# A change to a kernel

A Trainium2 kernel in Tile for eight cores. Each change is traced through the code before it is run; then its result is given, and at the end why.

## The inputs

From the reference program:

~~~python
kernel_name = 'mk_rec_standalone_d1_rec_r8_928428'
~~~

The reference program's inputs, by name, type and shape, before any split over the cores:

~~~text
r_strength: bfloat16 [512, 4, 4]
r_x: bfloat16 [512, 256]
L0_rec_er_W1: bfloat16 [256, 256]
L0_rec_er_b1: bfloat16 [256]
L0_rec_er_g1: bfloat16 [256]
L0_rec_er_be1: bfloat16 [256]
L0_rec_er_W2: bfloat16 [2048, 256]
L0_rec_er_b2: bfloat16 [2048]
L0_rec_ei_W1: bfloat16 [256, 256]
L0_rec_ei_b1: bfloat16 [256]
L0_rec_ei_g1: bfloat16 [256]
L0_rec_ei_be1: bfloat16 [256]
L0_rec_ei_W2: bfloat16 [2048, 256]
L0_rec_ei_b2: bfloat16 [2048]
L0_rec_Wq_r: bfloat16 [512, 512]
L0_rec_bq_r: bfloat16 [512]
L0_rec_Wq_i: bfloat16 [512, 512]
L0_rec_bq_i: bfloat16 [512]
L0_rec_Wk_r: bfloat16 [512, 512]
L0_rec_bk_r: bfloat16 [512]
L0_rec_Wk_i: bfloat16 [512, 512]
L0_rec_bk_i: bfloat16 [512]
L0_rec_Wv_r: bfloat16 [512, 512]
L0_rec_bv_r: bfloat16 [512]
L0_rec_Wv_i: bfloat16 [512, 512]
L0_rec_bv_i: bfloat16 [512]
L0_rec_Wo_r: bfloat16 [512, 512]
L0_rec_bo_r: bfloat16 [512]
L0_rec_Wo_i: bfloat16 [512, 512]
L0_rec_bo_i: bfloat16 [512]
L0_rec_int_Wr: bfloat16 [4, 512, 512]
L0_rec_int_Wi: bfloat16 [4, 512, 512]
L0_rec_meas_Mr: bfloat16 [512, 512]
L0_rec_meas_Mi: bfloat16 [512, 512]
L0_rec_post_W: bfloat16 [512, 512]
L0_rec_post_b: bfloat16 [512]
L0_rec_post_g: bfloat16 [512]
L0_rec_post_be: bfloat16 [512]
~~~

## The kernel

This version passes the check below.

~~~python
import numpy as np
import ml_dtypes
from concourse import mybir
from concourse.kernels.custom_comms.mesh import tile_mesh_allgather_device
AF = mybir.ActivationFunctionType
OP = mybir.AluOpType
AX = mybir.AxisListType
ET = mybir.EngineType
BF = mybir.dt.bfloat16
F32 = mybir.dt.float32
ALL = ("core_a", "core_b", "hbm")
P = "L0_rec_"
TINY = 2.0 ** -60
LNEXP = "natural_log_exp_and_others"
def input_shard_spec():
    return {"r_x": (ALL, None), "r_strength": (ALL, None, None)}
def _ap(t):
    return t[tuple(slice(None) for _ in t.shape)]
def _consts():
    c = np.zeros((128, 424), np.float32)
    p = np.arange(128)
    c[p, p] = 1.0
    for m in range(64):
        c[m + 64, 128 + m] = 1.0
        c[m, 128 + 64 + m] = -1.0
    c[p, 256 + p % 32] = 1.0
    c[p, 288 + p % 8] = 1.0
    c[p, 296 + p % 64] = 1.0
    c[p, 360 + p % 64] = -1.0
    return c.astype(ml_dtypes.bfloat16)
def kernel(tc, ins, outs):
    with tc.manual_schedule(engines={ET.PE, ET.Activation, ET.DVE, ET.SP, ET.Pool}):
        _body(tc, ins, outs)
SEGS = ((0, 2, 256), (1, 4, 128), (3, 4, 128))
QS = ((0, 0, slice(0, 256, 2)), (0, 128, slice(256, 512, 2)), (1, 0, slice(1, 512, 4)), (2, 0, slice(3, 512, 4)))
def _body(tc, ins, outs):
    nc = tc.nc
    I = lambda n: _ap(ins[P + n])
    cdram = nc.inline_tensor(_consts(), "kconsts")
    with tc.sbuf_pool(name="w", bufs=1) as wp, tc.sbuf_pool(name="k", bufs=2) as kp, \
            tc.psum_pool(name="ps", bufs=8) as pp:
        def bank(dt=F32, n=512):
            return pp.tile([128, n], dt, name="bank", tag="bank")
        mm = nc.tensor.matmul
        V, A_, G = nc.vector, nc.scalar, nc.gpsimd
        rowt = wp.tile([1, 2, 256], BF, name="rowt")
        one1 = wp.tile([1, 64], BF, name="one1")
        V.memset(one1[:], 1.0)
        browA = wp.tile([128, 128], BF, name="browA")
        V.memset(browA[:], 0.0)
        zero = wp.tile([128, 512], BF, name="zero")
        V.memset(zero[:], 0.0)
        browB = wp.tile([128, 128], BF, name="browB")
        V.memset(browB[:], 0.0)
        cst = wp.tile([128, 424], BF, name="cst")
        ident = cst[:, 0:128]
        perm = cst[:, 128:256]
        msk = cst[:, 288:296]
        d64 = cst[:, 296:360]
        xn = wp.tile([64, 256], BF, name="xn")
        w1n = wp.tile([128, 2, 2, 256], BF, name="w1n")
        a128 = lambda n: I(n).rearrange("(a b) -> a b", b=128)
        a64 = lambda n: I(n).rearrange("(a b) -> a b", b=64)
        w2T = wp.tile([128, 2, 2, 2048], BF, name="w2T")
        w2n = wp.tile([128, 2, 16, 256], BF, name="w2n")
        G.dma_start(out=cst[:], in_=cdram[:, :])
        nc.sync.dma_start(out=xn[:], in_=_ap(ins["r_x"]))
        A_.dma_start(out=w1n[:, 0], in_=I("er_W1").rearrange("(c p) k -> p c k", p=128))
        nc.sync.dma_start(out=w1n[:, 1], in_=I("ei_W1").rearrange("(c p) k -> p c k", p=128))
        for r, t in enumerate(("er", "ei")):
            G.dma_start(out=rowt[:, r], in_=I(t + "_b1").unsqueeze(0))
        for r, t in enumerate(("er", "ei")):
            for g in range(4):
                nc.sync.dma_start(out=w2n[:, r, 4 * g:4 * g + 4],
                                  in_=I(t + "_W2")[512 * g:512 * g + 512].rearrange("(c p) k -> p c k", p=128))
        for r, t in enumerate(("er", "ei")):
            (A_ if r == 0 else G).dma_start(out=browA[2 * r:2 * r + 2, :], in_=a128(t + "_g1"))
            (A_ if r == 0 else G).dma_start(out=browA[4 + 2 * r:6 + 2 * r, :], in_=a128(t + "_be1"))
        for r, t in enumerate(("er", "ei")):
            (A_ if r == 0 else G).dma_start(out=browA[32 + 16 * r:48 + 16 * r, :], in_=a128(t + "_b2"))
        A_.preload_act_table(AF.Gelu)
        st = wp.tile([128, 2, 4], BF, name="st")
        pbt = wp.tile([128, 3, 256], BF, name="pbt")
        BD = wp.tile([128, 8, 2, 128], BF, name="BD")
        def late_loads():
            for o, nm in ((0, "bq"), (8, "bk")):
                for r, t in enumerate(("_r", "_i")):
                    G.dma_start(out=browB[o:o + 8, 64 * r:64 * r + 64], in_=a64(nm + t))
            for o, nm in ((16, "bv"), (24, "bo")):
                for r, t in enumerate(("_r", "_i")):
                    G.dma_start(out=browB[o + 4 * r:o + 4 * r + 4, :], in_=a128(nm + t))
            G.memset(BD[:], 0.0)
        def later_loads():
            for i in range(2):
                G.dma_start(out=st[64 * i:64 * i + 64],
                            in_=_ap(ins["r_strength"]).rearrange("b (s i) j -> i b s j", i=2)[i])
            for k, t in enumerate(("post_b", "post_g", "post_be")):
                for o in range(2):
                    G.dma_start(out=pbt[64 * o:64 * o + 64, k],
                                in_=I(t)[256 * o:256 * o + 256].unsqueeze(0).broadcast_to([64, 256]))
        wq = {}
        for nm in ("Wq", "Wk", "Wv", "Wo"):
            wq[nm] = wp.tile([128, 2, 4, 512], BF, name=nm)
            for r, t in enumerate(("_r", "_i")):
                nc.sync.dma_start_transpose(out=wq[nm][:, r], in_=I(nm + t))
        iw = []
        for s, (e0, es, w) in enumerate(SEGS):
            iw.append([wp.tile([128, 4, 4, w], BF, name=f"iw{s}{k}") for k in range(2)])
            for k, t in enumerate(("int_Wr", "int_Wi")):
                nc.sync.dma_start_transpose(out=iw[s][k][:].rearrange("p c n e -> p c (n e)"),
                                            in_=I(t).rearrange("n e k -> (n e) k")[e0::es])
        mw = wp.tile([128, 2, 4, 512], BF, name="mw")
        for r, t in enumerate(("meas_Mr", "meas_Mi")):
            nc.sync.dma_start_transpose(out=mw[:, r], in_=I(t))
        pw = wp.tile([128, 4, 512], BF, name="pw")
        nc.sync.dma_start_transpose(out=pw[:], in_=I("post_W"))
        onec = wp.tile([128, 1], BF, name="onec")
        V.memset(onec[:], 1.0)
        e8 = wp.tile([128, 1], F32, name="e8")
        V.memset(e8[:], 1e-8)
        l8 = wp.tile([128, 1], F32, name="l8")
        V.memset(l8[:], float(np.log(0.125)))
        nh = wp.tile([128, 1], F32, name="nh")
        V.memset(nh[:], -0.5)
        epsc = wp.tile([128, 2], F32, name="epsc")
        V.memset(epsc[:, 0:1], 0.0)
        V.memset(epsc[:, 1:2], 256 * 1e-5)
        tny = wp.tile([128, 1], F32, name="tny")
        V.memset(tny[:], TINY)
        def warm(n, w=512):
            wb = bank()
            for _ in range(n):
                mm(wb[:, 0:w], lhsT=zero[:, 0:128], rhs=zero[:, 0:w], start=True, stop=True)
        def rsqrt_pool(out, in_, eps, sgn=None):
            t = kp.tile([128, 1], F32, name="rsq")
            if sgn is None:
                V.tensor_scalar(t[:], in_, eps, None, OP.add)
            else:
                V.tensor_scalar(t[:], in_, sgn, eps, OP.mult, OP.add)
            G.tensor_tensor(out, t[:], nh[:], OP.pow)
        warm(8)
        tb = bank(BF, 1024)
        for c in range(2):
            nc.tensor.transpose(tb[:, 64 * c:64 * c + 64], xn[:, 128 * c:128 * c + 128], ident[0:64, 0:64])
        xT = wp.tile([128, 2, 64], BF, name="xT")
        V.tensor_copy(xT[:].rearrange("p a b -> p (a b)"), tb[:, 0:128])
        w1T = wp.tile([128, 2, 2, 256], BF, name="w1T")
        for r in range(2):
            tw = bank(BF, 1024)
            for k in range(2):
                for c in range(2):
                    nc.tensor.transpose(tw[:, 256 * k + 128 * c:256 * k + 128 * c + 128],
                                        w1n[:, r, c, 128 * k:128 * k + 128], ident)
            (V.tensor_copy if r == 0 else A_.copy)(w1T[:, r].rearrange("p a b -> p (a b)"), tw[:, 0:512])
        hp = bank()
        for r in range(2):
            o = hp[64 * r:64 * r + 64, 0:256]
            mm(o, lhsT=one1[:], rhs=rowt[:, r], start=True, stop=False)
            for k in range(2):
                mm(o, lhsT=xT[:, k, :], rhs=w1T[:, r, k, :], start=False, stop=(k == 1))
        bs = kp.tile([128, 6], F32, name="bs")
        mv = kp.tile([128, 2], F32, name="mv")
        V.bn_stats(bs[:], hp[:, 0:256])
        V.bn_aggr(mv[:], bs[:])
        rst = kp.tile([128, 1], F32, name="rst")
        rsqrt_pool(rst[:], mv[:, 1:2], 1e-5)
        late_loads()
        def w2t(r, g, eng):
            tw = bank(BF, 1024)
            for k in range(2):
                for c in range(4):
                    nc.tensor.transpose(tw[:, 512 * k + 128 * c:512 * k + 128 * c + 128],
                                        w2n[:, r, 4 * g + c, 128 * k:128 * k + 128], ident)
            eng(w2T[:, r, :, 512 * g:512 * g + 512], tw[:].rearrange("p (k m) -> p k m", k=2))
        w2t(0, 0, A_.copy)
        w2t(0, 1, V.tensor_copy)
        bps = bank(BF, 1024)
        nc.tensor.transpose(bps[:, 0:128], browA[:], ident)
        bcA = wp.tile([128, 8], F32, name="bcA")
        V.tensor_copy(bcA[:], bps[:, 0:8])
        xh = wp.tile([128, 256], BF, name="xh")
        V.tensor_scalar(xh[:], hp[:, 0:256], mv[:, 0:1], rst[:], OP.subtract, OP.mult)
        w2t(0, 2, A_.copy)
        w2t(0, 3, V.tensor_copy)
        tp = bank(BF, 1024)
        for c in range(2):
            nc.tensor.transpose(tp[:, 128 * c:128 * c + 128], xh[:, 128 * c:128 * c + 128], ident)
        hT = wp.tile([128, 2, 2, 64], BF, name="hT")
        for r in range(2):
            for c in range(2):
                A_.activation(hT[:, r, c, :], tp[:, 128 * c + 64 * r:128 * c + 64 * r + 64], AF.Gelu,
                              bias=bcA[:, 4 + 2 * r + c:5 + 2 * r + c], scale=bcA[:, 2 * r + c:2 * r + c + 1])
        A_.preload_act_table_set(LNEXP)
        sT = wp.tile([128, 2, 4, 256], BF, name="sT")
        def sproj(r):
            sps = [bank(), bank()]
            for hb in range(2):
                for cc in range(2):
                    a = 32 + 16 * r + 2 * hb + cc
                    sel = ident[:, a:a + 13:4].unsqueeze(1).unsqueeze(3).broadcast_to([128, 8, 4, 8])
                    mm(sps[hb][:, 256 * cc:256 * cc + 256], lhsT=browA[:], rhs=sel, start=(cc == 0), stop=False,
                       skip_group_check=True)
            for hb in range(2):
                ps = sps[hb]
                for cc in range(2):
                    ch = 2 * hb + cc
                    for n in range(4):
                        o = ps[:, 256 * cc:256 * cc + 256].rearrange("p (g n b) -> p n g b", g=8, n=4)[:, n]
                        m0 = n * 512 + ch * 128
                        for k in range(2):
                            mm(o, lhsT=w2T[:, r, k, m0:m0 + 128], rhs=hT[:, r, k, :], start=False,
                               stop=(k == 1), skip_group_check=True)
                dst = sT[:, r, 2 * hb:2 * hb + 2, :].rearrange("p a b -> p (a b)")
                (A_.copy if hb == 0 else V.tensor_copy)(dst, ps[:])
        w2t(1, 0, V.tensor_copy)
        w2t(1, 1, V.tensor_copy)
        sproj(0)
        w2t(1, 2, A_.copy)
        w2t(1, 3, V.tensor_copy)
        sproj(1)
        bpb = bank(BF, 1024)
        nc.tensor.transpose(bpb[:, 0:128], browB[:], ident)
        bcB = wp.tile([128, 32], F32, name="bcB")
        V.tensor_copy(bcB[:], bpb[:, 0:32])
        later_loads()
        S = wp.tile([128, 2, 2, 128], BF, name="S")
        G.tensor_tensor(S[:].rearrange("p a c (j b) -> p (a c j) b", b=64),
                        st[:].rearrange("p a j -> p (a j)").unsqueeze(2).broadcast_to([128, 8, 64]),
                        d64.unsqueeze(1).broadcast_to([128, 8, 64]), OP.mult)
        avg = wp.tile([128, 2, 64], F32, name="avg")
        G.tensor_scalar(avg[:], d64.unsqueeze(1).broadcast_to([128, 2, 64]), 1.0 / 512, None, OP.mult)
        qT = wp.tile([128, 8, 256], BF, name="qT")
        qP = wp.tile([128, 8, 256], BF, name="qP")
        kT = wp.tile([128, 8, 256], BF, name="kT")
        vv = wp.tile([128, 2, 2, 512], BF, name="vv")
        def proj(nm, dst, bo, hp_, eng):
            ps = bank()
            for q in range(2):
                h = 2 * hp_ + q
                for k in range(4):
                    for r in range(2):
                        mm(ps[64 * r:64 * r + 64, 256 * q:256 * q + 256], lhsT=wq[nm][:, r, k, 64 * h:64 * h + 64],
                           rhs=sT[:, r, k, :], start=(k == 0), stop=(k == 3))
            if eng == 0:
                for q in range(2):
                    h = 2 * hp_ + q
                    A_.activation(dst[:, h, :], ps[:, 256 * q:256 * q + 256], AF.Identity, bias=bcB[:, bo + h:bo + h + 1])
            else:
                V.tensor_tensor(dst[:, 2 * hp_:2 * hp_ + 2, :], ps[:].rearrange("p (a b) -> p a b", a=2),
                                bcB[:, bo + 2 * hp_:bo + 2 * hp_ + 2].unsqueeze(2).broadcast_to([128, 2, 256]), OP.add)
            return ps
        def qproj(hp_):
            ps = proj("Wq", qT, 0, hp_, 0)
            hs = slice(2 * hp_, 2 * hp_ + 2)
            v = ps[:].rearrange("p (a b) -> p a b", a=2)
            bias = bcB[:, hs].unsqueeze(2).broadcast_to([128, 2, 256])
            V.tensor_tensor(qP[0:64, hs, :], v[64:128], bias[64:128], OP.add)
            V.scalar_tensor_tensor(qP[64:128, hs, :], v[0:64], -1.0, bias[0:64], OP.mult, OP.subtract)
        def scores(hc):
            sc = bank()
            for a in range(2):
                lq = (qT, qP)[a]
                for hh in range(4):
                    h = 4 * hc + hh
                    for t in range(2):
                        c0 = 256 * a + 32 * (2 * hh + t)
                        for j in range(4):
                            g = 128 * t + 32 * j
                            mm(sc[32 * j:32 * j + 32, c0:c0 + 32],
                               lhsT=lq[:, h, g:g + 32], rhs=kT[:, h, g:g + 32], start=True, stop=True)
            return sc
        def softmax_ops(hc, sc):
            red = kp.tile([128, 64], F32, name="red")
            tm = kp.tile([128, 64, 8], F32, name="tm")
            m2 = kp.tile([128, 32], F32, name="m2")
            mg = kp.tile([128, 8, 4], F32, name="mg")
            mx = kp.tile([128, 8], F32, name="mx")
            sm = kp.tile([128, 8], F32, name="sm")
            wt = kp.tile([128, 8, 4], BF, name="wt")
            we = kp.tile([128, 8, 32], BF, name="we")
            wT = kp.tile([128, 8, 32], BF, name="wT")
            def bd(j, eng):
                o = BD[32 * j:32 * j + 32, 4 * hc:4 * hc + 4, :, 32 * j:32 * j + 32].rearrange("p h t f -> p (h t) f")
                eng(o, wT[32 * j:32 * j + 32])
            return dict(
                tm=lambda: V.tensor_tensor(tm[:], sc[:].rearrange("p (g b) -> p g b", b=8),
                                           msk.unsqueeze(1).broadcast_to([128, 64, 8]), OP.mult),
                red=lambda: V.tensor_reduce(red[:], tm[:], AX.X, OP.add),
                sq=lambda: V.tensor_tensor(red[:], red[:], red[:], OP.mult),
                m2=lambda: V.tensor_tensor(m2[:], red[:, 0:32], red[:, 32:64], OP.add),
                ln=lambda: A_.activation(m2[:], m2[:], AF.Ln, bias=e8[:]),
                mag=lambda: A_.activation(mg[:].rearrange("p a b -> p (a b)"), m2[:], AF.Exp, bias=l8[:], scale=0.5),
                mx=lambda: V.tensor_reduce(mx[:], mg[:], AX.X, OP.max),
                sub=lambda: V.tensor_tensor(mg[:], mg[:], mx[:].unsqueeze(2).broadcast_to([128, 8, 4]), OP.subtract),
                exp=lambda: A_.activation(mg[:], mg[:], AF.Exp),
                sum=lambda: V.tensor_reduce(sm[:], mg[:], AX.X, OP.add),
                rec=lambda: V.reciprocal(sm[:], sm[:]),
                wt=lambda: V.tensor_tensor(wt[:], mg[:], sm[:].unsqueeze(2).broadcast_to([128, 8, 4]), OP.mult),
                we=lambda: V.tensor_tensor(we[:].rearrange("p a (b c) -> p (a b) c", c=8),
                                           wt[:].rearrange("p a b -> p (a b)").unsqueeze(2).broadcast_to([128, 32, 8]),
                                           msk.unsqueeze(1).broadcast_to([128, 32, 8]), OP.mult),
                tr=lambda: V.transpose(wT[:].rearrange("p a b -> p (a b)"), we[:].rearrange("p a b -> p (a b)")),
                bd0=lambda: [bd(j, V.tensor_copy) for j in range(2)],
                bd1=lambda: [bd(j, V.tensor_copy) for j in range(2, 4)],
                bdm=lambda: [bd(j, e) for j, e in enumerate((V.tensor_copy, V.tensor_copy, A_.copy, G.tensor_copy))],
            )
        def steps(ops, names):
            for n in names.split():
                ops[n]()
        def vproj(t, r, eng):
            ps = bank()
            for k in range(4):
                mm(ps[:], lhsT=sT[:, r, k, 128 * t:128 * t + 128], rhs=wq["Wv"][:, r, k, :], start=(k == 0), stop=(k == 3))
            (A_.copy if eng == 0 else V.tensor_copy)(vv[:, t, r, :], ps[:])
        oT = [wp.tile([128, 4, 256], BF, name=f"oT{r}") for r in range(2)]
        def attn_out(hc):
            obs = {}
            for r in (1, 0):
                for cc in range(2):
                    ob = obs[r, cc] = bank()
                    for t in range(2):
                        for par in range(2):
                            h = 4 * hc + 2 * cc + par
                            mm(ob[64 * par:64 * par + 64, 128 * t:128 * t + 128],
                               lhsT=vv[:, t, r, 64 * h:64 * h + 64], rhs=BD[:, h, t, :], start=True, stop=True)
            return obs
        def out_evac(hc, r, cc, ob, eng):
            b = bcB[:, 16 + 4 * r + 2 * hc + cc:17 + 4 * r + 2 * hc + cc]
            if eng == 0:
                A_.activation(oT[r][:, 2 * hc + cc, :], ob[:, 0:256], AF.Identity, bias=b)
            else:
                V.tensor_scalar(oT[r][:, 2 * hc + cc, :], ob[:, 0:256], b, None, OP.add)
        aT = [wp.tile([128, 4, 4, 2, 32], BF, name=f"aT{r}") for r in range(3)]
        wops = {}
        def wo(hc, r):
            for ep in range(2):
                if hc == 0:
                    wops[r, ep] = bank()
                ps = wops[r, ep]
                for e2 in range(2):
                    ec = 2 * ep + e2
                    o = ps[:, 256 * e2:256 * e2 + 256].rearrange("p (n g f) -> p g n f", n=4, g=8)
                    for c in (2 * hc, 2 * hc + 1):
                        mm(o, lhsT=wq["Wo"][:, r, c, 128 * ec:128 * ec + 128], rhs=oT[r][:, c, :],
                           start=(c == 0 and e2 == 0), stop=(c == 3), skip_group_check=True)
                if hc == 1:
                    b0 = 24 + 4 * r + 2 * ep
                    dst = aT[r][:, 2 * ep:2 * ep + 2].rearrange("p e n t f -> p e (n t f)")
                    if ep == 0:
                        for e2 in range(2):
                            A_.activation(dst[:, e2], ps[:, 256 * e2:256 * e2 + 256], AF.Identity,
                                          bias=bcB[:, b0 + e2:b0 + e2 + 1])
                    else:
                        V.tensor_tensor(dst, ps[:].rearrange("p (e f) -> p e f", e=2),
                                        bcB[:, b0:b0 + 2].unsqueeze(2).broadcast_to([128, 2, 256]), OP.add)
        def neg(ep):
            V.tensor_scalar(aT[2][:, 2 * ep:2 * ep + 2].rearrange("p e n t f -> p (e n t f)"),
                            aT[1][:, 2 * ep:2 * ep + 2].rearrange("p e n t f -> p (e n t f)"), -1.0, None, OP.mult)
        RI = [None] * 4
        def integ(q_, w):
            s, c0, _ = QS[q_]
            if RI[q_] is None:
                RI[q_] = bank()
            kq = [(k, q) for k in range(4) for q in range(2)]
            if q_ == 0:
                kq = [(k, q) for q in (1, 0) for k in range(4)]
            for i, (k, q) in enumerate(kq):
                a = aT[((0, 2), (1, 0))[q][w]]
                for n in range(4):
                    h, f = 64 * (n % 2), 256 * q + 128 * (n // 2)
                    mm(RI[q_][h:h + 64, f:f + 128], lhsT=a[:, k, n].rearrange("p t f -> p (t f)"),
                       rhs=iw[s][w][:, k, n, c0:c0 + 128], start=(w == 0 and i == 0 and n < 2),
                       stop=(w == 1 and k == 3), skip_group_check=True)
        class Quarter:
            def __init__(self, i):
                self.i = i
                self.sq = wp.tile([128, 2, 256], BF, name=f"sqr{i}")
                self.rib = wp.tile([128, 2, 256], BF, name=f"rib{i}")
                self.m2 = wp.tile([128, 256], BF, name=f"mq{i}")
                self.lg = wp.tile([128, 256], F32, name=f"lg{i}")
                self.rv = wp.tile([128, 256], BF, name=f"rv{i}")
                self.z = wp.tile([128, 256], BF, name=f"z{i}")
                self.u = wp.tile([128, 2, 256], BF, name=f"u{i}")
                self.c = wp.tile([128, 2, 256], BF, name=f"c{i}")
            def sqr(self, rib_act):
                A_.activation(self.sq[:].rearrange("p q f -> p (q f)"), RI[self.i][:], AF.Square)
                V.tensor_tensor(self.m2[:], self.sq[:, 0], self.sq[:, 1], OP.add)
                (A_.copy if rib_act else V.tensor_copy)(self.rib[:].rearrange("p q f -> p (q f)"), RI[self.i][:])
            def lnexp(self):
                G.tensor_scalar(self.z[:], self.m2[:], 0.0, None, OP.is_equal)
                A_.activation(self.lg[:], self.m2[:], AF.Ln, bias=tny[:])
                A_.activation(self.rv[:], self.lg[:], AF.Exp, scale=-0.5)
            def unit(self):
                V.tensor_tensor(self.u[:], self.rib[:], self.rv[:].unsqueeze(1).broadcast_to([128, 2, 256]), OP.mult)
            def mix(self, zsep=False):
                self.A = bank()
                self.C = bank()
                self.zsep = zsep
                av = self.A[:].rearrange("p (q d e) -> p q d e", q=2, d=2)
                for d in range(2):
                    for i in range(2):
                        mm(av[:, :, d], lhsT=S[:, i, d], rhs=self.u[:, :, 128 * i:128 * i + 128],
                           start=(d == 0 and i == 0), stop=(i == 1), skip_group_check=True)
                for d in range(2):
                    for i in range(2):
                        mm(self.C[:, 128 * d:128 * d + 128], lhsT=S[:, i, d], rhs=self.z[:, 128 * i:128 * i + 128],
                           start=(d == 0 and i == 0), stop=(zsep and i == 1), skip_group_check=True)
            def vsum(self):
                V.tensor_tensor(self.rv[:], self.c[:, 0], self.c[:, 1], OP.add)
                V.tensor_tensor(self.rv[:], self.C[:, 0:256], self.rv[:], OP.add)
            def dots(self):
                V.tensor_tensor(self.c[:].rearrange("p q f -> p (q f)"), self.A[:],
                                self.u[:].rearrange("p q f -> p (q f)"), OP.mult)
            def mix_split(self):
                self.Ad = [bank(), bank()]
                self.Cd = [bank(), bank()]
                for d in range(2):
                    for i in range(2):
                        mm(self.Ad[d][:, 0:256].rearrange("p (q e) -> p q e", q=2), lhsT=S[:, i, d],
                           rhs=self.u[:, :, 128 * i:128 * i + 128], start=(i == 0), stop=(i == 1))
                for d in range(2):
                    for i in range(2):
                        mm(self.Cd[d][:, 0:128], lhsT=S[:, i, d], rhs=self.z[:, 128 * i:128 * i + 128],
                           start=(i == 0), stop=False, skip_group_check=True)
            def dots_split(self, d):
                f = slice(128 * d, 128 * d + 128)
                V.tensor_tensor(self.c[:, :, f], self.Ad[d][:, 0:256].rearrange("p (q e) -> p q e", q=2),
                                self.u[:, :, f], OP.mult)
            def dsum_split(self, d):
                f = slice(128 * d, 128 * d + 128)
                for q in range(2):
                    mm(self.Cd[d][:, 0:128], lhsT=ident, rhs=self.c[:, q, f], start=False, stop=(q == 1),
                       skip_group_check=True)
            def weigh_split(self, d):
                V.tensor_tensor(tq[:, d, :, QS[self.i][2]], self.rib[:, :, 128 * d:128 * d + 128],
                                self.Cd[d][:, 0:128].unsqueeze(1).broadcast_to([128, 2, 128]), OP.mult)
            def dsum(self):
                for q in range(2):
                    mm(self.C[:, 0:256], lhsT=ident, rhs=self.c[:, q], start=False, stop=(q == 1), skip_group_check=True)
            def ccopy(self):
                A_.copy(self.rv[:], self.C[:, 0:256])
            def weigh(self, eng, copied=False):
                out = tq[:, :, :, QS[self.i][2]].rearrange("p t q e -> p q t e")
                cv = (self.rv[:] if copied else self.C[:, 0:256]).rearrange("p (t e) -> p t e", t=2)
                for q in range(2):
                    eng.tensor_tensor(out[:, q], self.rib[:, q].rearrange("p (t e) -> p t e", t=2), cv, OP.mult)
        tq = wp.tile([128, 2, 2, 512], BF, name="tq")
        def tail():
            sps = [bank(), bank()]
            s3 = wp.tile([128, 4, 3, 64], BF, name="s3")
            for cp in range(2):
                v = sps[cp][:, 0:256].rearrange("p (c k b) -> p c k b", c=2, k=2)
                for cc in range(2):
                    for q in range(2):
                        for i in range(2):
                            e = 128 * (2 * cp + cc)
                            mm(v[:, cc, q, :], lhsT=tq[:, i, q, e:e + 128], rhs=d64, start=(i == 0), stop=(i == 1))
                (V.tensor_copy if cp == 0 else A_.copy)(s3[:, 2 * cp:2 * cp + 2, 1:3], v)
            for cp in range(2):
                V.tensor_scalar(s3[:, 2 * cp:2 * cp + 2, 0], s3[:, 2 * cp:2 * cp + 2, 2], -1.0, None, OP.mult)
            warm(2)
            ssq = wp.tile([128, 4, 2, 64], BF, name="ssq")
            V.tensor_tensor(ssq[:], s3[:, :, 1:3], s3[:, :, 1:3], OP.mult)
            amp = wp.tile([128, 4, 64], BF, name="amp")
            po = bank()
            npb = bank()
            mps = [bank(), bank()]
            for op_ in range(2):
                mp = mps[op_]
                for w, k in ((0, 1), (1, 0)):
                    for o2 in range(2):
                        oc = 2 * op_ + o2
                        for d in range(4):
                            mm(mp[:, 128 * o2:128 * o2 + 128], lhsT=mw[:, w, d, 128 * oc:128 * oc + 128],
                               rhs=s3[:, d, k:k + 2].rearrange("p q b -> p (q b)"),
                               start=(w == 0 and d == 0 and o2 == 0), stop=(w == 1 and d == 3), skip_group_check=True)
            for d in range(4):
                for q in range(2):
                    for o in range(2):
                        mm(npb[64 * o:64 * o + 64, 0:1], lhsT=ssq[:, d, q, :], rhs=onec[:],
                           start=(d == 0 and q == 0), stop=(d == 3 and q == 1))
            for op_ in range(2):
                msq = kp.tile([128, 2, 2, 64], F32, name="msq")
                A_.activation(msq[:].rearrange("p o q b -> p (o q b)"), mps[op_][:, 0:256], AF.Square)
                ma = kp.tile([128, 2, 64], F32, name="ma")
                V.tensor_tensor(ma[:], msq[:, :, 0, :], msq[:, :, 1, :], OP.add)
                A_.activation(ma[:], ma[:], AF.Ln, bias=tny[:])
                A_.activation(amp[:, 2 * op_:2 * op_ + 2], ma[:], AF.Exp, scale=0.5)
            A_.preload_act_table(AF.Gelu)
            rn = kp.tile([128, 1], F32, name="rn")
            rsqrt_pool(rn[:], npb[:, 0:1], 1e-8)
            for k in range(4):
                for o in range(2):
                    mm(po[64 * o:64 * o + 64, 0:256], lhsT=amp[:, k, :], rhs=pw[:, k, 256 * o:256 * o + 256],
                       start=(k == 0), stop=(k == 3))
            ap_ = bank()
            mm(ap_[:, 0:2], lhsT=avg[:].rearrange("p a b -> p (a b)"), rhs=epsc[:], start=True, stop=False,
               skip_group_check=True)
            warm(2)
            y = kp.tile([128, 256], F32, name="y")
            sums = kp.tile([128, 2], F32, name="sums")
            V.scalar_tensor_tensor(y[:], po[:, 0:256], rn[:], pbt[:, 0, :], OP.mult, OP.add, accum_out=sums[:, 0:1])
            y2 = kp.tile([128, 256], F32, name="y2")
            V.scalar_tensor_tensor(y2[:], y[:], 1.0, y[:], OP.mult, OP.mult, accum_out=sums[:, 1:2])
            mm(ap_[:, 0:2], lhsT=avg[:].rearrange("p a b -> p (a b)"), rhs=sums[:], start=False, stop=True,
               skip_group_check=True)
            me = kp.tile([128, 2], F32, name="me")
            V.tensor_copy(me[:], ap_[:, 0:2])
            nv = kp.tile([128, 2], F32, name="nv")
            V.tensor_scalar(nv[:, 0:1], me[:, 0:1], me[:, 0:1], None, OP.mult)
            V.tensor_tensor(nv[:, 1:2], me[:, 1:2], nv[:, 0:1], OP.subtract)
            rs2 = kp.tile([128, 1], F32, name="rs2")
            G.tensor_tensor(rs2[:], nv[:, 1:2], nh[:], OP.pow)
            V.scalar_tensor_tensor(y[:], y[:], me[:, 0:1], pbt[:, 1, :], OP.subtract, OP.mult)
            V.scalar_tensor_tensor(y[:], y[:], rs2[:], pbt[:, 2, :], OP.mult, OP.add)
            return y
        for i in range(4):
            qproj(i)
        for i in range(3):
            proj("Wk", kT, 8, i, 0)
        sc0 = scores(0)
        proj("Wk", kT, 8, 3, 0)
        s0 = softmax_ops(0, sc0)
        steps(s0, "tm red sq m2 ln mag")
        vproj(0, 0, 0)
        sc1 = scores(1)
        s1 = softmax_ops(1, sc1)
        steps(s0, "mx sub exp")
        vproj(0, 1, 0)
        s1["tm"]()
        s0["sum"]()
        s1["red"]()
        s0["rec"]()
        s1["sq"]()
        s0["wt"]()
        s1["m2"]()
        steps(s1, "ln mag")
        steps(s0, "we")
        vproj(1, 0, 0)
        steps(s0, "tr")
        vproj(1, 1, 0)
        steps(s1, "mx")
        steps(s0, "bd0")
        steps(s1, "sub exp")
        steps(s0, "bd1")
        ob0 = attn_out(0)
        for r in (1, 0):
            for cc in range(2):
                out_evac(0, r, cc, ob0[r, cc], 0)
        steps(s1, "sum rec wt we tr bdm")
        wo(0, 1)
        ob1 = attn_out(1)
        for r in (1, 0):
            for cc in range(2):
                out_evac(1, r, cc, ob1[r, cc], cc)
        wo(0, 0)
        wo(1, 1)
        wo(1, 0)
        neg(0)
        neg(1)
        Q = [Quarter(i) for i in range(4)]
        integ(0, 0)
        integ(0, 1)
        Q[0].sqr(False)
        Q[0].lnexp()
        Q[0].unit()
        integ(1, 0)
        integ(1, 1)
        Q[1].sqr(False)
        Q[1].lnexp()
        integ(2, 0)
        Q[1].unit()
        integ(2, 1)
        Q[0].mix(zsep=True)
        Q[0].dots()
        Q[2].sqr(True)
        Q[2].lnexp()
        Q[0].vsum()
        Q[0].weigh(G, True)
        integ(3, 0)
        integ(3, 1)
        Q[2].unit()
        Q[1].mix()
        Q[2].mix()
        Q[3].sqr(False)
        Q[1].dots()
        Q[1].dsum()
        Q[3].lnexp()
        Q[1].ccopy()
        Q[1].weigh(G, True)
        Q[2].dots()
        Q[2].dsum()
        warm(1)
        Q[3].unit()
        Q[3].mix_split()
        warm(1)
        Q[3].dots_split(0)
        Q[3].dots_split(1)
        Q[3].dsum_split(0)
        Q[3].dsum_split(1)
        warm(1)
        Q[2].weigh(V)
        Q[3].weigh_split(0)
        Q[3].weigh_split(1)
        y = tail()
        yo = wp.tile([128, 256], BF, name="yo")
        every = wp.tile([128, 8, 256], BF, name="every")
        A_.activation(yo[:], y[:], AF.Gelu)
        ov = _ap(outs[0]).rearrange("(r b) (o f) -> o b r f", r=8, o=2)
        with tc.collective(replica_groups=[list(range(8))], shared_outs=[every[0:64], every[64:128]], sems=2) as cc:
            for o in range(2):
                sl = slice(64 * o, 64 * o + 64)
                cc.remote_dma_broadcast_einops(every[sl], yo[sl], remote_sem=cc.sems[o], repeat="R p f -> S p R f")
            for o in range(2):
                cc.wait_inc(cc.sems[o], 16, acquire=[every[64 * o:64 * o + 64]])
        for o in range(2):
            (nc.sync if o == 0 else A_).dma_start(out=ov[o], in_=every[64 * o:64 * o + 64])
~~~

## The check

Each version is built for the chip and then run in the instruction-level simulator with its race detector on. The run must end, and the outputs must be finite and agree with the reference within bounds. A version can fail by a data race, a semaphore race, a deadlock, NaN or inf, wrong values, a read of memory that it has not written, or a refusal by the build. The simulator fills memory that was never written with NaN and refuses most reads of bytes that still belong to an earlier tile. Tile gives a tile its slot at its first write; tiles of one tag take their slots in the order in which the code first writes them, while other ready work may be reordered; a deadlock over slots is found when the kernel is built. The race detector takes semaphore waits and drains, with what follows from them, as order. Queue order serves between TensorE's matmuls and transposes, except in the row-tile case below; on another engine it does not order a compute instruction's write after an earlier compute instruction's read, whatever the distance. It also counts as data races, when nothing orders them, two engines on one PSUM bank and 32-partition quadrant, reads included; two matmuls from different row tiles of one tiling mode into one bank and quadrant; and two Pool instructions in which different Q7 cores both read or both write the same 16 partitions, the cores being counted from each operand's start partition. A wait on an engine's compute instruction covers its earlier compute instructions. Most reads of SBUF or PSUM bytes last written under another tensor's name are refused, padding included.

## Change 1, to the kernel above

~~~diff
--- before.py
+++ after.py
@@ -17,7 +17,7 @@
 def _ap(t):
     return t[tuple(slice(None) for _ in t.shape)]
 def _consts():
-    c = np.zeros((128, 424), np.float32)
+    c = np.zeros((128, 432), np.float32)
     p = np.arange(128)
     c[p, p] = 1.0
     for m in range(64):
@@ -27,6 +27,7 @@
     c[p, 288 + p % 8] = 1.0
     c[p, 296 + p % 64] = 1.0
     c[p, 360 + p % 64] = -1.0
+    c[:, 424:432] = np.where(p[:, None] % 8 == np.arange(8)[None], 0.0, -1e30)
     return c.astype(ml_dtypes.bfloat16)
 def kernel(tc, ins, outs):
     with tc.manual_schedule(engines={ET.PE, ET.Activation, ET.DVE, ET.SP, ET.Pool}):
@@ -52,7 +53,7 @@
         V.memset(zero[:], 0.0)
         browB = wp.tile([128, 128], BF, name="browB")
         V.memset(browB[:], 0.0)
-        cst = wp.tile([128, 424], BF, name="cst")
+        cst = wp.tile([128, 432], BF, name="cst")
         ident = cst[:, 0:128]
         perm = cst[:, 128:256]
         msk = cst[:, 288:296]
@@ -83,12 +84,6 @@
         pbt = wp.tile([128, 3, 256], BF, name="pbt")
         BD = wp.tile([128, 8, 2, 128], BF, name="BD")
         def late_loads():
-            for o, nm in ((0, "bq"), (8, "bk")):
-                for r, t in enumerate(("_r", "_i")):
-                    G.dma_start(out=browB[o:o + 8, 64 * r:64 * r + 64], in_=a64(nm + t))
-            for o, nm in ((16, "bv"), (24, "bo")):
-                for r, t in enumerate(("_r", "_i")):
-                    G.dma_start(out=browB[o + 4 * r:o + 4 * r + 4, :], in_=a128(nm + t))
             G.memset(BD[:], 0.0)
         def later_loads():
             for i in range(2):
@@ -98,6 +93,12 @@
                 for o in range(2):
                     G.dma_start(out=pbt[64 * o:64 * o + 64, k],
                                 in_=I(t)[256 * o:256 * o + 256].unsqueeze(0).broadcast_to([64, 256]))
+        for o, nm in ((0, "bq"), (8, "bk")):
+            for r, t in enumerate(("_r", "_i")):
+                nc.sync.dma_start(out=browB[o:o + 8, 64 * r:64 * r + 64], in_=a64(nm + t))
+        for o, nm in ((16, "bv"), (24, "bo")):
+            for r, t in enumerate(("_r", "_i")):
+                nc.sync.dma_start(out=browB[o + 4 * r:o + 4 * r + 4, :], in_=a128(nm + t))
         wq = {}
         for nm in ("Wq", "Wk", "Wv", "Wo"):
             wq[nm] = wp.tile([128, 2, 4, 512], BF, name=nm)
@@ -151,7 +152,19 @@
                 for c in range(2):
                     nc.tensor.transpose(tw[:, 256 * k + 128 * c:256 * k + 128 * c + 128],
                                         w1n[:, r, c, 128 * k:128 * k + 128], ident)
-            (V.tensor_copy if r == 0 else A_.copy)(w1T[:, r].rearrange("p a b -> p (a b)"), tw[:, 0:512])
+            V.tensor_copy(w1T[:, r].rearrange("p a b -> p (a b)"), tw[:, 0:512])
+        def w2t(r, g, eng):
+            tw = bank(BF, 1024)
+            for k in range(2):
+                for c in range(4):
+                    nc.tensor.transpose(tw[:, 512 * k + 128 * c:512 * k + 128 * c + 128],
+                                        w2n[:, r, 4 * g + c, 128 * k:128 * k + 128], ident)
+            if eng is None:
+                A_.copy(w2T[:, r, 0, 512 * g:512 * g + 512], tw[:, 0:512])
+                V.tensor_copy(w2T[:, r, 1, 512 * g:512 * g + 512], tw[:, 512:1024])
+            else:
+                eng(w2T[:, r, :, 512 * g:512 * g + 512], tw[:].rearrange("p (k m) -> p k m", k=2))
+        w2t(0, 0, A_.copy)
         hp = bank()
         for r in range(2):
             o = hp[64 * r:64 * r + 64, 0:256]
@@ -165,19 +178,11 @@
         rst = kp.tile([128, 1], F32, name="rst")
         rsqrt_pool(rst[:], mv[:, 1:2], 1e-5)
         late_loads()
-        def w2t(r, g, eng):
-            tw = bank(BF, 1024)
-            for k in range(2):
-                for c in range(4):
-                    nc.tensor.transpose(tw[:, 512 * k + 128 * c:512 * k + 128 * c + 128],
-                                        w2n[:, r, 4 * g + c, 128 * k:128 * k + 128], ident)
-            eng(w2T[:, r, :, 512 * g:512 * g + 512], tw[:].rearrange("p (k m) -> p k m", k=2))
-        w2t(0, 0, A_.copy)
-        w2t(0, 1, V.tensor_copy)
         bps = bank(BF, 1024)
         nc.tensor.transpose(bps[:, 0:128], browA[:], ident)
         bcA = wp.tile([128, 8], F32, name="bcA")
         V.tensor_copy(bcA[:], bps[:, 0:8])
+        w2t(0, 1, V.tensor_copy)
         xh = wp.tile([128, 256], BF, name="xh")
         V.tensor_scalar(xh[:], hp[:, 0:256], mv[:, 0:1], rst[:], OP.subtract, OP.mult)
         w2t(0, 2, A_.copy)
@@ -190,7 +195,6 @@
             for c in range(2):
                 A_.activation(hT[:, r, c, :], tp[:, 128 * c + 64 * r:128 * c + 64 * r + 64], AF.Gelu,
                               bias=bcA[:, 4 + 2 * r + c:5 + 2 * r + c], scale=bcA[:, 2 * r + c:2 * r + c + 1])
-        A_.preload_act_table_set(LNEXP)
         sT = wp.tile([128, 2, 4, 256], BF, name="sT")
         def sproj(r):
             sps = [bank(), bank()]
@@ -200,24 +204,23 @@
                     sel = ident[:, a:a + 13:4].unsqueeze(1).unsqueeze(3).broadcast_to([128, 8, 4, 8])
                     mm(sps[hb][:, 256 * cc:256 * cc + 256], lhsT=browA[:], rhs=sel, start=(cc == 0), stop=False,
                        skip_group_check=True)
-            for hb in range(2):
-                ps = sps[hb]
+            for n, hb in ((0, 0), (0, 1), (1, 0), (1, 1), (2, 0), (2, 1), (3, 0), (3, 1)):
                 for cc in range(2):
-                    ch = 2 * hb + cc
-                    for n in range(4):
-                        o = ps[:, 256 * cc:256 * cc + 256].rearrange("p (g n b) -> p n g b", g=8, n=4)[:, n]
-                        m0 = n * 512 + ch * 128
-                        for k in range(2):
-                            mm(o, lhsT=w2T[:, r, k, m0:m0 + 128], rhs=hT[:, r, k, :], start=False,
-                               stop=(k == 1), skip_group_check=True)
-                dst = sT[:, r, 2 * hb:2 * hb + 2, :].rearrange("p a b -> p (a b)")
-                (A_.copy if hb == 0 else V.tensor_copy)(dst, ps[:])
+                    o = sps[hb][:, 256 * cc:256 * cc + 256].rearrange("p (g n b) -> p n g b", g=8, n=4)[:, n]
+                    m0 = n * 512 + (2 * hb + cc) * 128
+                    for k in range(2):
+                        mm(o, lhsT=w2T[:, r, k, m0:m0 + 128], rhs=hT[:, r, k, :], start=False,
+                           stop=(k == 1), skip_group_check=True)
+                if n == 3:
+                    dst = sT[:, r, 2 * hb:2 * hb + 2, :].rearrange("p a b -> p (a b)")
+                    (A_.copy if hb == 0 else V.tensor_copy)(dst, sps[hb][:])
         w2t(1, 0, V.tensor_copy)
         w2t(1, 1, V.tensor_copy)
+        w2t(1, 2, V.tensor_copy)
         sproj(0)
-        w2t(1, 2, A_.copy)
-        w2t(1, 3, V.tensor_copy)
+        w2t(1, 3, None)
         sproj(1)
+        A_.preload_act_table_set(LNEXP)
         bpb = bank(BF, 1024)
         nc.tensor.transpose(bpb[:, 0:128], browB[:], ident)
         bcB = wp.tile([128, 32], F32, name="bcB")
@@ -258,6 +261,9 @@
             V.scalar_tensor_tensor(qP[64:128, hs, :], v[0:64], -1.0, bias[0:64], OP.mult, OP.subtract)
         def scores(hc):
             sc = bank()
+            mm(sc[:], lhsT=ident[0:8, 0:8].unsqueeze(1).broadcast_to([8, 16, 8]),
+               rhs=cst[0:8, 424:432].unsqueeze(1).broadcast_to([8, 64, 8]), start=True, stop=False,
+               skip_group_check=True)
             for a in range(2):
                 lq = (qT, qP)[a]
                 for hh in range(4):
@@ -267,11 +273,11 @@
                         for j in range(4):
                             g = 128 * t + 32 * j
                             mm(sc[32 * j:32 * j + 32, c0:c0 + 32],
-                               lhsT=lq[:, h, g:g + 32], rhs=kT[:, h, g:g + 32], start=True, stop=True)
+                               lhsT=lq[:, h, g:g + 32], rhs=kT[:, h, g:g + 32], start=False, stop=True,
+                               skip_group_check=True)
             return sc
         def softmax_ops(hc, sc):
             red = kp.tile([128, 64], F32, name="red")
-            tm = kp.tile([128, 64, 8], F32, name="tm")
             m2 = kp.tile([128, 32], F32, name="m2")
             mg = kp.tile([128, 8, 4], F32, name="mg")
             mx = kp.tile([128, 8], F32, name="mx")
@@ -283,9 +289,7 @@
                 o = BD[32 * j:32 * j + 32, 4 * hc:4 * hc + 4, :, 32 * j:32 * j + 32].rearrange("p h t f -> p (h t) f")
                 eng(o, wT[32 * j:32 * j + 32])
             return dict(
-                tm=lambda: V.tensor_tensor(tm[:], sc[:].rearrange("p (g b) -> p g b", b=8),
-                                           msk.unsqueeze(1).broadcast_to([128, 64, 8]), OP.mult),
-                red=lambda: V.tensor_reduce(red[:], tm[:], AX.X, OP.add),
+                red=lambda: V.tensor_reduce(red[:], sc[:].rearrange("p (g b) -> p g b", b=8), AX.X, OP.max),
                 sq=lambda: V.tensor_tensor(red[:], red[:], red[:], OP.mult),
                 m2=lambda: V.tensor_tensor(m2[:], red[:, 0:32], red[:, 32:64], OP.add),
                 ln=lambda: A_.activation(m2[:], m2[:], AF.Ln, bias=e8[:]),
@@ -332,27 +336,26 @@
                 V.tensor_scalar(oT[r][:, 2 * hc + cc, :], ob[:, 0:256], b, None, OP.add)
         aT = [wp.tile([128, 4, 4, 2, 32], BF, name=f"aT{r}") for r in range(3)]
         wops = {}
-        def wo(hc, r):
-            for ep in range(2):
-                if hc == 0:
-                    wops[r, ep] = bank()
-                ps = wops[r, ep]
-                for e2 in range(2):
-                    ec = 2 * ep + e2
-                    o = ps[:, 256 * e2:256 * e2 + 256].rearrange("p (n g f) -> p g n f", n=4, g=8)
-                    for c in (2 * hc, 2 * hc + 1):
-                        mm(o, lhsT=wq["Wo"][:, r, c, 128 * ec:128 * ec + 128], rhs=oT[r][:, c, :],
-                           start=(c == 0 and e2 == 0), stop=(c == 3), skip_group_check=True)
-                if hc == 1:
-                    b0 = 24 + 4 * r + 2 * ep
-                    dst = aT[r][:, 2 * ep:2 * ep + 2].rearrange("p e n t f -> p e (n t f)")
-                    if ep == 0:
-                        for e2 in range(2):
-                            A_.activation(dst[:, e2], ps[:, 256 * e2:256 * e2 + 256], AF.Identity,
-                                          bias=bcB[:, b0 + e2:b0 + e2 + 1])
-                    else:
-                        V.tensor_tensor(dst, ps[:].rearrange("p (e f) -> p e f", e=2),
-                                        bcB[:, b0:b0 + 2].unsqueeze(2).broadcast_to([128, 2, 256]), OP.add)
+        def wo(hc, r, ep):
+            if hc == 0:
+                wops[r, ep] = bank()
+            ps = wops[r, ep]
+            for e2 in range(2):
+                ec = 2 * ep + e2
+                o = ps[:, 256 * e2:256 * e2 + 256].rearrange("p (n g f) -> p g n f", n=4, g=8)
+                for c in (2 * hc, 2 * hc + 1):
+                    mm(o, lhsT=wq["Wo"][:, r, c, 128 * ec:128 * ec + 128], rhs=oT[r][:, c, :],
+                       start=(c == 0 and e2 == 0), stop=(c == 3), skip_group_check=True)
+            if hc == 1:
+                b0 = 24 + 4 * r + 2 * ep
+                dst = aT[r][:, 2 * ep:2 * ep + 2].rearrange("p e n t f -> p e (n t f)")
+                if r == 1:
+                    for e2 in range(2):
+                        A_.activation(dst[:, e2], ps[:, 256 * e2:256 * e2 + 256], AF.Identity,
+                                      bias=bcB[:, b0 + e2:b0 + e2 + 1])
+                else:
+                    V.tensor_tensor(dst, ps[:].rearrange("p (e f) -> p e f", e=2),
+                                    bcB[:, b0:b0 + 2].unsqueeze(2).broadcast_to([128, 2, 256]), OP.add)
         def neg(ep):
             V.tensor_scalar(aT[2][:, 2 * ep:2 * ep + 2].rearrange("p e n t f -> p (e n t f)"),
                             aT[1][:, 2 * ep:2 * ep + 2].rearrange("p e n t f -> p (e n t f)"), -1.0, None, OP.mult)
@@ -363,7 +366,7 @@
                 RI[q_] = bank()
             kq = [(k, q) for k in range(4) for q in range(2)]
             if q_ == 0:
-                kq = [(k, q) for q in (1, 0) for k in range(4)]
+                kq = [(k + 2 * g, q) for g in range(2) for q in (1, 0) for k in range(2)]
             for i, (k, q) in enumerate(kq):
                 a = aT[((0, 2), (1, 0))[q][w]]
                 for n in range(4):
@@ -519,43 +522,38 @@
         for i in range(3):
             proj("Wk", kT, 8, i, 0)
         sc0 = scores(0)
+        s0 = softmax_ops(0, sc0)
+        steps(s0, "red sq m2 ln mag")
         proj("Wk", kT, 8, 3, 0)
-        s0 = softmax_ops(0, sc0)
-        steps(s0, "tm red sq m2 ln mag")
+        steps(s0, "mx sub exp")
         vproj(0, 0, 0)
         sc1 = scores(1)
         s1 = softmax_ops(1, sc1)
-        steps(s0, "mx sub exp")
+        steps(s0, "sum rec wt we")
+        steps(s1, "red sq m2 ln mag")
         vproj(0, 1, 0)
-        s1["tm"]()
-        s0["sum"]()
-        s1["red"]()
-        s0["rec"]()
-        s1["sq"]()
-        s0["wt"]()
-        s1["m2"]()
-        steps(s1, "ln mag")
-        steps(s0, "we")
+        steps(s0, "tr")
+        steps(s0, "bd0 bd1")
+        steps(s1, "mx sub exp")
         vproj(1, 0, 0)
-        steps(s0, "tr")
         vproj(1, 1, 0)
-        steps(s1, "mx")
-        steps(s0, "bd0")
-        steps(s1, "sub exp")
-        steps(s0, "bd1")
+        steps(s1, "sum rec wt we tr bd0 bd1")
         ob0 = attn_out(0)
         for r in (1, 0):
             for cc in range(2):
-                out_evac(0, r, cc, ob0[r, cc], 0)
-        steps(s1, "sum rec wt we tr bdm")
-        wo(0, 1)
+                out_evac(0, r, cc, ob0[r, cc], cc)
         ob1 = attn_out(1)
+        wo(0, 1, 0)
+        wo(0, 1, 1)
         for r in (1, 0):
             for cc in range(2):
                 out_evac(1, r, cc, ob1[r, cc], cc)
-        wo(0, 0)
-        wo(1, 1)
-        wo(1, 0)
+        wo(0, 0, 0)
+        wo(0, 0, 1)
+        wo(1, 1, 0)
+        wo(1, 0, 0)
+        wo(1, 1, 1)
+        wo(1, 0, 1)
         neg(0)
         neg(1)
         Q = [Quarter(i) for i in range(4)]
@@ -588,10 +586,10 @@
         Q[3].lnexp()
         Q[1].ccopy()
         Q[1].weigh(G, True)
+        Q[3].unit()
         Q[2].dots()
         Q[2].dsum()
         warm(1)
-        Q[3].unit()
         Q[3].mix_split()
         warm(1)
         Q[3].dots_split(0)
~~~

### Trace

1. Hunks in order.
- `_consts` and `cst`: 424 to 432 columns; the new columns hold 0 where `p % 8` equals the column and -1e30 elsewhere.
- `browB` loads: from the Pool queue inside `late_loads` to `nc.sync`, before the `wq` transposes.
- `w1T`: both evacuations on Vector.
- `w2t`: defined earlier, with a split mode for `eng is None`. `w2t(0, 0)` goes before `hp`, and `w2t(0, 1)` after `bcA`.
- The LNEXP preload goes after `sproj(1)`; `sproj` loops n outside hb.
- `scores`: a mask matmul opens the bank and the score matmuls use `start=False`. `tm` is dropped and `red` becomes a max read from PSUM.
- `wo` takes `ep`; evacuation engines are chosen by r. `integ` reorders `kq` for quarter 0.
- The main sequence is reordered; `Q[3].unit()` moves up.

2. Constants. `cdram[:, :]` and `cst` are both [128, 432], so the DMA shapes match. -1e30 is within bf16 range. All 432 columns are written under the name `cst` by one DMA. `cst` itself grows by 16 bytes per partition, while two `tm` slots of 2048 bytes go. Closed.

3. `browB`. `V.memset(browB[:], 0.0)` is followed by eight DMAs on SP. Rows 0:8 and 8:16 get two 64-column halves each; rows 16:24 and 24:32 get [4,128] blocks, with `512/128 = 4`. Together they cover rows 0:32, and rows 32:128 stay zero. Could a DMA land before the memset? Both name the tile, so Tile adds the wait, and the memset is among the first Vector instructions and waits for nothing on SP. The reader, `nc.tensor.transpose(bpb[:, 0:128], browB[:], ident)`, comes later and depends on all of them. The transposes still all issue from SP, one stream, so the transpose-stream hazard is not opened; the Trainium skill says a transpose beside ordinary DMAs needs nothing. Closed.

4. `late_loads` now holds only the `BD` memset on Pool. `bdm` is no longer called, so `BD` is filled only by Vector copies through `bd0` and `bd1`, covering j = 0..3. The memset precedes them in code and Tile orders the two engines. No Pool pair with shifted partitions is added.

5. `w2t(1, 3, None)`. `A_.copy(... tw[:, 0:512])` and `V.tensor_copy(... tw[:, 512:1024])` read one 2 KiB bank on all quadrants. Is that a bank conflict? It would be if unordered. Both reads are of one tile, and Tile serializes any same-bank pair of two engines within a tensor, so they run one after the other. Their destinations, k = 0 and k = 1 of `w2T`, are disjoint. Closed by that tracker.

6. Early banks. Order of first writes: warm, tb, tw, tw, w2t(0,0), hp, bps, w2t(0,1) make eight; w2t(0,2) is the ninth. By then tb, both `tw` and w2t(0,0) have their evacuations earlier in the code. Only `hp` lives long, until `xh`, which precedes w2t(0,2). No engine's earlier instruction needs a later release. `sproj` holds two banks, and the adjacent w2t tiles are evacuated at once. No cycle.

7. `sproj`. The bias matmul with cc=0 has `start=True`, and cc=1 writes columns whose bits are clear, so it overwrites. First trip n=0, hb=0: m0 = 0 and 128. Middle n=2, hb=1: 1024+256 = 1280 and 1408. Last n=3, hb=1: 1536+256 = 1792 and 1920, ending at 2048. Each (n, ch) pair occurs once with both k. The copy at n=3 follows the last write to that hb's bank. All four groups of each r are written before its `sproj`: `w2t(1, 3, None)` precedes `sproj(1)`. Closed.

8. Activation table. Between the four Gelu calls and the moved preload, Scalar runs only copies; the skill's ScalarE page says copy is in every set. Ln and Exp come after the preload.

9. Mask matmul. The stationary operand is `ident[0:8, 0:8]` repeated 16 times: 8 rows by 128 columns. The moving operand is [8, 64, 8]: 512 columns, one bank. The result at (m, n) is the mask at (m%8, n%8). Zero times -1e30 is a zero, so no NaN. Is a stationary pattern with a zero step legal? It is partition dim plus [0,16],[1,8], starts at partition 0, and is bf16; the general operand form is a start address with step/count pairs. No printed rule forbids the repeated step, but it is new for a stationary operand and leaves some build risk.

10. Accumulation. The skill's PSUM page states that `first_mm` clears the bank over the written quadrants and then sets the bits of written columns; here that is all 128 partitions and 512 columns. Each score matmul, M=32 and N=32 with `start=False`, then adds. Every (quadrant j, c0) pair is hit once: c0 = 0, 32, ..., 224 for a=0 and 256..480 for a=1.

11. Row tiles. Does K=8 followed by K=128 count as a race in one bank? K=8 with M=128 is a 32-row by 128-column mode at row 0; K=128 with M=32 is a 128-row mode. The race needs two different row tiles of one tiling mode. Both start at row 0 and the modes differ, so TensorE queue order serves.

12. The max. On the diagonal, 0 + score is the exact fp32 score. Elsewhere it is about -1e30. Partition p has b = p%8, since each 32-column group is (n b) with b innermost, and c0 is a multiple of 32. Each group of eight contains exactly one diagonal element, so the max returns it with its sign, as the masked sum did. `sq` therefore never squares -1e30. `tensor_reduce` has one PSUM input and an SBUF output. Closed.

13. Order of softmax and projections. `scores(0)` needs heads 0..3, supplied by `proj("Wk"...)` for 0 and 1. `scores(1)` needs 4..7, and the fourth projection precedes it. s0 runs red..mag, mx sub exp, sum rec wt we, tr, bd0 bd1; s1 has the same order. Each kp tag of `softmax_ops` has two tiles for two slots. All four `vproj` calls precede `attn_out(0)`.

14. Late banks. ob0 takes four and ob1 four. The two `wo(0, 1, *)` banks follow and can take slots released by `out_evac(0, ...)`, which precedes `attn_out(1)`. `wo(0, 0, *)` comes after ob1's evacuation, leaving four wops live. No cycle.

15. `wo`. For hc=0, the first matmul with e2=0, c=0 clears the bank; e2=1 overwrites clear bits. hc=1 uses the stored bank and adds c=2,3 before evacuating. Each of the eight (hc, r, ep) calls occurs once. `neg` on Vector reads `aT[1]` written by Scalar, and Tile orders that.

16. `integ(0, ·)`. `kq` is (0,1),(1,1),(0,0),(1,0),(2,1),(3,1),(2,0),(3,0): all eight. At i=0, n=0 and n=1 clear partitions 0-63 and 64-127; everything else starts clear and overwrites, then adds. k=3 is last for each q. `Q[3].unit()` needs only `rib` and `rv`, ready from `sqr` and `lnexp`, and takes no bank.

17. Weighing. No fault was found. The riskiest new access is the mask matmul in `scores`: its values are closed by the full-bank `start=True` followed by `start=False` and by one diagonal element in each group of eight. What remains is builder acceptance of the repeated stationary pattern. The forecast is a pass.

Verdict before the run: it passes the check (chance of passing: 83 in 100).

### Result

The version was refused by the build.

~~~text
AssertionError: matmul: the stationary operand (lhsT) lowers to [[432, 8], [0, 16], [1, 8]], which must be a [K, M] pattern with exactly one free dimension (got 3 dims including the partition dim); slice or rearrange lhsT so its free dims merge (the compiler back end: "RHS AP can only have one free dimension")
~~~

## Trying a fix

The whole message concerns the mask matmul that change 1 added to `scores`. Its `lhsT=ident[0:8, 0:8].unsqueeze(1).broadcast_to([8, 16, 8])` lowers to [432, 8], the 8 partitions at the row pitch of `cst`, then [0, 16] for the sixteen repeats and [1, 8] for the columns. Steps 0 and 1 cannot merge, so there are two free dimensions where the build takes one. Step 9 named this pattern as a build risk but kept it. To keep the one mask matmul, the repair must supply 128 stationary columns at one step and still put mask(m % 8, n % 8) in the bank. `_consts` already fills columns 424:432 on all 128 partitions by `p % 8`, so the plain `ident` as stationary with all 128 mask rows moving gives exactly that, without another constant. The other stationary operands, `S[:, i, d]`, `browA[:]` and the flattened `avg` and `aT` views among them, each have one free dimension.

~~~diff
--- before.py
+++ after.py
@@ -262,6 +262,6 @@
         def scores(hc):
             sc = bank()
-            mm(sc[:], lhsT=ident[0:8, 0:8].unsqueeze(1).broadcast_to([8, 16, 8]),
-               rhs=cst[0:8, 424:432].unsqueeze(1).broadcast_to([8, 64, 8]), start=True, stop=False,
+            mm(sc[:], lhsT=ident,
+               rhs=cst[:, 424:432].unsqueeze(1).broadcast_to([128, 64, 8]), start=True, stop=False,
                skip_group_check=True)
             for a in range(2):
~~~

`ident` lowers to one free dimension of 128 columns, and the repeat moves wholly to the moving operand, where `sel` in `sproj` already repeats by zero steps. Output row m takes mask row m, so the diagonal stays 0 and the rest about -1e30. Mask and score matmuls now both have K=128, hence one row tile. No space or bank is added. What remains is a later fault of the reordered sequence that the refusal hid; a pass is likely. Chance of passing: 88 in 100.

The patched version passed the check.

The run confirms that the build takes `lhsT=ident` and that the whole changed kernel then passes, values and race detector included; it was not run on a chip. The patch cures the fault and adds no order. It keeps the mask matmul and the max, and gives up only the contraction over 8 rows for one over all 128. The printed code shows no other place to mend.

## Why change 1 failed

The deciding rule stands in the message itself: the stationary operand must be a [K, M] pattern with exactly one free dimension. Two free dimensions longer than 1 merge only where the outer step equals the inner step times the inner count. Here that would be 8, and the broadcast gives 0. The moving operand is not held to this, as `sel` in `sproj` shows. Before the change `scores` had only `lhsT=lq[:, h, g:g + 32]`, a plain slice.

On a chip. The build refuses this version, so no program exists and nothing reaches a chip.

The trace in hindsight. Step 9 went wrong. It wrote out the pattern, "partition dim plus [0,16],[1,8]", then relied on "No printed rule forbids the repeated step". It took the general operand form with several step/count pairs to hold for a stationary operand, though it noted that the repeat was "new for a stationary operand".

The printed code gave a warning, not the rule: the lhsT operands elsewhere are plain slices or flattened with `rearrange`, as in `avg[:].rearrange("p a b -> p (a b)")`, while among the matmul operands multi-dimensional broadcasts such as `sel` stand only as `rhs`. A zero-step repeat cannot be flattened that way.

Step 17 named the right operand as the remaining risk but still forecast a pass. The values that steps 10 and 12 derived needed no correction: the patched version builds the same mask and passed.

To carry over. When a change gives a matmul a broadcast or multi-dimensional lhsT, lower the pattern by hand and check that its free dimensions merge into one; a zero-step repeat ahead of a longer run does not, though the moving operand may have one.
